# A change to a kernel

A Trainium2 kernel in raw Bass. Each change is traced through the code before it is run; then its result is given, and at the end why.

## The inputs

The reference program's inputs, by name, type and shape:

~~~text
dense_ctx: float32 [2048, 16]
ids: int32 [2048, 32]
tbl_0: float32 [125000, 16]
tbl_1: float32 [12500, 16]
tbl_2: float32 [1000, 16]
tbl_3: float32 [1250, 16]
tbl_4: float32 [12500, 16]
tbl_5: float32 [1000, 16]
tbl_6: float32 [1250, 16]
tbl_7: float32 [12500, 16]
tbl_8: float32 [1250, 16]
tbl_9: float32 [12500, 16]
tbl_10: float32 [1250, 16]
tbl_11: float32 [1250, 16]
tbl_12: float32 [1250, 16]
tbl_13: float32 [125000, 16]
tbl_14: float32 [1250, 16]
tbl_15: float32 [12500, 16]
tbl_16: float32 [12500, 16]
tbl_17: float32 [125000, 16]
tbl_18: float32 [12500, 16]
tbl_19: float32 [1250, 16]
tbl_20: float32 [1000, 16]
tbl_21: float32 [12500, 16]
tbl_22: float32 [1000, 16]
tbl_23: float32 [125000, 16]
tbl_24: float32 [12500, 16]
tbl_25: float32 [125000, 16]
tbl_26: float32 [12500, 16]
tbl_27: float32 [1250, 16]
tbl_28: float32 [12500, 16]
tbl_29: float32 [1000, 16]
tbl_30: float32 [125000, 16]
tbl_31: float32 [125000, 16]
W_top1: float32 [208, 512]
b_top1: float32 [512]
W_top2: float32 [512, 256]
b_top2: float32 [256]
W_top3: float32 [256, 1]
L0_rec_W0: float32 [32, 32, 64]
L0_rec_W1: float32 [32, 64, 64]
L0_rec_W2: float32 [32, 64, 64]
~~~

## The kernel

This version passes the check below. Parts that the changes do not touch are left out, as marked.

~~~python
import concourse.bass as bass
from concourse import mybir
from contextlib import ExitStack
F32 = mybir.dt.float32
I32 = mybir.dt.int32
ALU = mybir.AluOpType
ACT = mybir.ActivationFunctionType
AX = mybir.AxisListType
P = 128
B, M, D, H = 2048, 32, 16, 64
NLAYER = 3
TILES = B // P
STEPS = 2 * TILES
CH = 512
DC = CH // P
COLS = 2 * CH
QUAD = 32
FB = 8
WIN = 8
ROWS = P + FB
ROWS_DMAS = 5
DRAM_STEPS = 4
A_TILES = 4
B_TILES = WIN - A_TILES
GROUPS = ((0, 2), (2, 2))
NA, NB_ = 3, 2
POOL_TILES = {1: (0, 2), 2: (4, 4)}
POOL_SLOT = {1: 4, 2: 0}
SLOT_TILES = 2
NSLOT = 4
SLOTS = {0: (("c", 0, 2), ("c", 2, 2)),
         1: (("x", 0, 2), ("x", 2, 2), ("x", 4, 2), ("x", 6, 2), ("s", 2, 2), ("s", 4, 2), ("s", 6, 2)),
         2: (("x", 0, 2), ("x", 2, 2), ("x", 4, 2), ("x", 6, 2), ("s", 0, 2), ("s", 2, 2))}
X_SLOTS = 4
TURN_IN_FIRST = {1: (1, 2)}
TURN_SLOT = {2: 5, 4: 3, 6: 1}
TURN_IN_SECOND = {s: (s // 2 + 1, TURN_SLOT.get(s, 0)) for s in range(2, STEPS - 2, 2)}
AHEAD = 8
IDS = 4
F1, F2 = 512, 256
NB = B // CH
ORDER = [(0, 0), (0, 1)]
for _s in range(STEPS + 1):
    ORDER += [(1, _s)] if _s < STEPS else []
    ORDER += [(0, _s + 1)] if 1 <= _s < STEPS - 1 else []
    ORDER += [(2, _s - 1)] if _s >= 1 else []
RUN = {run: n for n, run in enumerate(ORDER)}
FIRST_SLOT = {run: sum(len(SLOTS[layer]) for layer, _ in ORDER[:n]) for n, run in enumerate(ORDER)}
def x_slots_end(layer, s):
    return FIRST_SLOT[layer, s] + X_SLOTS
def slots_end(layer, s):
    return FIRST_SLOT[layer, s] + len(SLOTS[layer])
def turned(s):
    return 1 + sum(at <= s for at in TURN_IN_FIRST) + sum(at < s for at in TURN_IN_SECOND)
def gathers_issued(s):
    return min(M * TILES, M // 2 * (s + 5) + min(AHEAD, max(0, 2 * (s - 3))))
def row_field(r):
    return r % FB + FB * (r // QUAD % (M // FB))
PARTNER_BLOCKS = tuple((g, lo, hi, shift) for g in range(P // QUAD)
                       for lo, hi, shift in ((0, g, 0), (g, P // QUAD, 1)) if lo < hi)
SINGLE_BLOCKS = tuple((g, i, i + 1, int(i >= g)) for g in range(P // QUAD) for i in range(QUAD // FB))
PATTERN_COPIES = 3 * (P // QUAD) - 1
SECOND_TILE_LEAD = 20
def partner_row(p):
    g, i, u = p // QUAD, p // FB % (QUAD // FB), p % FB
    return QUAD * i + FB + u - (i >= g)
def cin(nc, dense_t, ids, tables, w_top1, b_top1, w_top2, b_top2, w_top3, w0_pair, w0_swap,
        w0_own, w1, w2, rows_dram, z_dram, out):
    ctx = ExitStack()
    with ctx:
        def sb(name, shape, dt=F32):
            return ctx.enter_context(nc.sbuf_tensor(name, shape, dt))
        def ps(name, shape):
            return ctx.enter_context(nc.psum_tensor(name, shape, F32))
        def sem(name):
            return ctx.enter_context(nc.semaphore(name))
# ... lines 77 to 83 left out
        rep_b = [sb(f"rep_b{n}", [P, B_TILES, COLS]) for n in range(NB_)]
        slots = [sb(f"slot{n}", [P, 2, SLOT_TILES, CH]) for n in range(NSLOT)]
        pool_prod = {layer: sb(f"pool_prod{layer}", [P, 2, n, CH]) for layer, (_, n) in POOL_TILES.items()}
        x_sb = {layer: sb(f"x_sb{layer}", [P, 2, CH]) for layer in (1, 2)}
        s_sb = {layer: sb(f"s_sb{layer}", [P, 2, CH]) for layer in (1, 2)}
        relu01 = sb("relu01", [P, P, D])
        relu2 = sb("relu2", [P, P, D])
        z01 = sb("z01", [P, P])
        z2 = sb("z2", [P, P])
        w0_sb = sb("w0_sb", [P, A_TILES, H])
        w0_own_sb = sb("w0_own_sb", [M, H])
        w12_sb = [sb(f"w{n}_sb", [P, 2 * WIN, H]) for n in (1, 2)]
        b1_sb = sb("b1_sb", [P, F1 // P])
        b2_sb = sb("b2_sb", [P, F2 // P])
        wt3 = sb("wt3", [P, F2 // P])
        w0_swap_sb = relu2[:, :, :].rearrange("p b d -> p (b d)")[:, 0:A_TILES * H]\
            .rearrange("p (t k) -> p t k", k=H)
        flat = [rep_a[n][:, :, :].rearrange("p a b -> p (a b)") for n in range(NA)]
        z_all = flat[2][:, 0:2 * B].rearrange("p (l n) -> p l n", l=2)
        flat_b = rep_b[0][:, :, :].rearrange("p a b -> p (a b)")
        wt1 = [flat_b[:, F1 * n:F1 * (n + 1)] for n in range(2)]
        wt2 = flat_b[:, 2 * F1:2 * F1 + 4 * F2].rearrange("p (t n) -> p t n", t=F1 // P)
        h1 = [flat[n // 2][:, 2 * B // 2 * (n % 2):2 * B // 2 * (n % 2 + 1)].rearrange("p (t c) -> p t c", t=F1 // P)
              for n in range(NB)]
        h2 = [pool_prod[2][:, :, :, :].rearrange("p c t n -> p (c t) n")[:, 2 * n:2 * n + 2, :] for n in range(NB)]
        y_sb = x_sb[1][:, 0, :]
        acc = [ps(f"acc{n}", [P, CH]) for n in range(2)]
        x_ps = ps("x_ps", [P, 2, CH])
        s_ps = ps("s_ps", [P, 2, CH])
        tr = ps("tr", [P, 2, CH])
# ... lines 114 to 117 left out
        partner_e = [flat[2][:, (ROWS + P * h) * half_d:(ROWS + P * (h + 1)) * half_d] for h in range(2)]
        def halves(bank):
            return [bank[:, c, :] for c in range(2)]
        tile_banks = [halves(x_ps), [bank[:, :] for bank in acc]] * 2
        squares1 = relu2[0:M, :, :].rearrange("p b d -> p (b d)")[:, COLS:2 * COLS]\
            .rearrange("p (c n) -> p c n", c=2)
        squares_of = [squares1 if s == 1 else squares for s in range(STEPS)]
        mlp_banks = [bank[:, c, :] for bank in (tr, x_ps, s_ps) for c in range(2)]
        ids_in = [sem(f"ids_in{n}") for n in range(IDS)]
        weights_in = sem("weights_in")
        w0_in = sem("w0_in")
# ... lines 129 to 142 left out
        slot_full = sem("slot_full")
        slot_used = sem("slot_used")
        pool_full = {layer: sem(f"pool_full{layer}") for layer in (1, 2)}
        pool_used = {layer: sem(f"pool_used{layer}") for layer in (1, 2)}
# ... lines 147 to 151 left out
        relu2_kept = sem("relu2_kept")
        z01_summed = sem("z01_summed")
        z2_summed = sem("z2_summed")
        z01_stored = sem("z01_stored")
        z2_stored = sem("z2_stored")
        mlp_in = sem("mlp_in")
        wt2_in = sem("wt2_in")
        z_early_in = sem("z_early_in")
        z_late_in = sem("z_late_in")
        mlp_full = sem("mlp_full")
        mlp_out = sem("mlp_out")
        y_stored = sem("y_stored")
        block = ctx.enter_context(nc.Block())
        def rep_tiles(s, t, n):
            if t < A_TILES:
                return rep_a[s % NA][:, t:t + n, :].rearrange("p t (c n) -> p c t n", c=2)
            return rep_b[s % NB_][:, t - A_TILES:t - A_TILES + n, :].rearrange("p t (c n) -> p c t n", c=2)
        def partner_rows(s, lo, hi, shift):
            return bass.AP(tensor=rows_dram.tensor,
                           offset=(ROWS * (s % DRAM_STEPS) + QUAD * lo + FB - shift) * COLS,
                           ap=[[QUAD * COLS, hi - lo], [COLS, FB], [1, COLS]])
# ... lines 173 to 183 left out
        def _(sp):
            def load_ids(i):
                if i >= IDS:
                    sp.wait_ge(gathered[i % 2], 16 * M * ((i - IDS) // 2 + 1))
                sp.dma_start(ids_sb[:, i % IDS, :], ids[bass.ts(i, P), :]).then_inc(ids_in[i % IDS], 16)
            def store_rows(s):
                if s >= DRAM_STEPS:
                    at = s - DRAM_STEPS
                    if at >= 2:
                        sp.wait_ge(partner_in, partner_total[at])
                    for g in range(len(GROUPS)):
                        sp.wait_ge(rep_a_in[at % NA][g], 16 * (at // NA + 1))
                        sp.wait_ge(rep_b_in[at % NB_][g], 16 * (at // NB_ + 1))
                sp.wait_ge(x0t_ready, s // 2 + 1)
                of = x0t[:, s % 2, :, :]
                for n in range(QUAD // FB):
                    sp.dma_start(bass.AP(tensor=rows_dram.tensor,
                                         offset=(ROWS * (s % DRAM_STEPS) + FB * n) * COLS,
                                         ap=[[P, H], [QUAD * COLS, M // FB], [1, P]]), of).then_inc(rows_stored[s % 2], 16)
                sp.dma_start(bass.AP(tensor=rows_dram.tensor, offset=(ROWS * (s % DRAM_STEPS) + P) * COLS,
                                     ap=[[P, H], [1, P]]), of[:, 0, :]).then_inc(rows_stored[s % 2], 16)
            def windows(s, t, n):
                return bass.AP(tensor=rows_dram.tensor, offset=(ROWS * (s % DRAM_STEPS) + t) * COLS,
                               ap=[[COLS, P], [COLS, n], [1, COLS]])
            def load_a(s, g):
                t, n = GROUPS[g]
                if s == 2:
                    sp.wait_ge(partner_shown, 2)
                elif s >= NA:
                    sp.wait_ge(slot_full, x_slots_end(2, s - NA) + g + 1)
                sp.dma_start(rep_a[s % NA][:, t:t + n, :], windows(s, t, n)).then_inc(rep_a_in[s % NA][g], 16)
            def load_b(s):
                for g, (t, n) in enumerate(GROUPS):
                    sp.dma_start(rep_b[s % NB_][:, t:t + n, :], windows(s, A_TILES + t, n))\
                        .then_inc(rep_b_in[s % NB_][g], 16)
            def load_partner(s):
                sp.wait_ge(rows_stored[s % 2], 16 * ROWS_DMAS * (s // 2 + 1))
                if s > 2:
                    sp.wait_ge(partner_shown, s)
                    sp.wait_ge(squared, s)
                for g, lo, hi, shift in SINGLE_BLOCKS:
                    sp.dma_start(partner[QUAD * g + FB * lo:QUAD * g + FB * hi, :, :]
                                 .rearrange("p c n -> p (c n)"), partner_rows(s, lo, hi, shift))\
                        .then_inc(partner_in, 16)
            def turned_rows(i, ahead_of_b=None):
                store_rows(2 * i)
                if ahead_of_b is not None:
                    sp.wait_ge(slot_full, x_slots_end(2, ahead_of_b - 2))
                    sp.wait_ge(pool_full[2], ahead_of_b - 1)
                    load_b(ahead_of_b)
                sp.wait_ge(rows_stored[0], 16 * ROWS_DMAS * (i + 1))
                if ahead_of_b is not None:
                    load_partner(2 * i)
                for g in range(len(GROUPS)):
                    load_a(2 * i, g)
                if ahead_of_b is None:
                    load_partner(2 * i)
                store_rows(2 * i + 1)
            def store_z01(i):
                sp.wait_ge(z01_summed, i + 1)
                sp.dma_start(z_dram[0, :, bass.ts(i, P)], z01[:, :]).then_inc(z01_stored, 16)
            def store_z2(j):
                sp.wait_ge(z2_summed, j + 1)
                for half in range(2):
                    sp.dma_start(z_dram[1, 0:H, bass.ts(2 * j + half, P)], z2[H * half:H * half + H, :])\
                        .then_inc(z2_stored, 16)
            for i in range(IDS):
                load_ids(i)
            sp.dma_start(w0_sb[:, :, :], w0_pair).then_inc(w0_in, 16)
            sp.dma_start(w0_swap_sb, w0_swap).then_inc(w0_in, 16)
            sp.dma_start(w0_own_sb[:, :], w0_own).then_inc(w0_in, 16)
            for n, w in enumerate((w1, w2)):
                sp.dma_start(w12_sb[n][:, :, :], w).then_inc(weights_in, 16)
            sp.dma_start(b1_sb[:, :], b_top1.rearrange("(t p) -> p t", p=P),
                         allow_slow_non_contiguous=True).then_inc(weights_in, 16)
            sp.dma_start(b2_sb[:, :], b_top2.rearrange("(t p) -> p t", p=P),
                         allow_slow_non_contiguous=True).then_inc(weights_in, 16)
            sp.dma_start(wt3[:, :], w_top3.rearrange("(t p) o -> p (t o)", p=P),
                         allow_slow_non_contiguous=True).then_inc(weights_in, 16)
            store_rows(1)
            store_rows(0)
# ... lines 265 to 270 left out
            for s in range(1, STEPS - 1):
                if s in TURN_IN_FIRST:
                    turned_rows(TURN_IN_FIRST[s][0])
                if s % 2 == 1 and s + 2 < STEPS:
                    load_partner(s + 2)
                if s % 2 == 0:
                    store_z01(s // 2 - 1)
                if s % 4 == 1 and s >= 5:
                    store_z2((s - 5) // 4)
                if TURN_IN_SECOND.get(s, (0, 1))[1] == 0:
                    turned_rows(TURN_IN_SECOND[s][0], s + 1)
                else:
                    sp.wait_ge(slot_full, x_slots_end(2, s - 1))
                    sp.wait_ge(pool_full[2], s)
                    load_b(s + 1)
# ... lines 286 to 289 left out
                        load_a(s + 2, g)
                if s % 2 == 1 and s // 2 + IDS < TILES:
                    load_ids(s // 2 + IDS)
            sp.wait_ge(slot_full, slots_end(2, STEPS - 3))
            sp.dma_start(z_all[H:H + D, 1, :], dense_t).then_inc(mlp_in, 16)
            early = 3 * CH
            sp.wait_ge(z01_stored, 16 * early // P)
            sp.wait_ge(z2_stored, 16 * early // P)
            sp.dma_start(z_all[:, 0, 0:early], z_dram[0, :, 0:early]).then_inc(z_early_in, 16)
            sp.dma_start(z_all[0:H, 1, 0:early], z_dram[1, 0:H, 0:early]).then_inc(z_early_in, 16)
            sp.wait_ge(slot_full, x_slots_end(2, STEPS - 2))
            sp.wait_ge(pool_full[2], STEPS - 1)
            sp.dma_start(wt1[0], w_top1[0:2 * H, :]).then_inc(mlp_in, 16)
            sp.dma_start(wt1[1][0:H + D, :], w_top1[2 * H:, :]).then_inc(mlp_in, 16)
            sp.dma_start(wt2, w_top2.rearrange("(t p) n -> p t n", p=P)).then_inc(wt2_in, 16)
            store_z01(TILES - 1)
            sp.wait_ge(z01_stored, 16 * TILES)
            sp.dma_start(z_all[:, 0, early:], z_dram[0, :, early:]).then_inc(z_late_in, 16)
            store_z2(TILES // 2 - 1)
            sp.wait_ge(z2_stored, 16 * TILES)
            sp.dma_start(z_all[0:H, 1, early:], z_dram[1, 0:H, early:]).then_inc(z_late_in, 16)
            sp.wait_ge(mlp_out, NB * (F1 // P + F2 // P) + 1)
            sp.dma_start(out.rearrange("(n c) o -> n (c o)", c=CH), y_sb[0:P:P // NB, :]).then_inc(y_stored, 16)
            sp.wait_ge(y_stored, 16)
        @block.gpsimd
        def _(pool):
            def gather(i, ms):
                pool.wait_ge(ids_in[i % IDS], 16 * (i // IDS + 1))
                if i >= 2:
                    pool.wait_ge(transposed, i - 1)
                if i == 2:
                    pool.wait_ge(rows_spread, M // FB + 1)
                    for h in range(2):
                        pool.wait_ge(partner_spread[h], PATTERN_COPIES)
                for m in ms:
                    nc.gpsimd.indirect_dma_start(
                        emb[i % 2][:, m, :], None, tables[m][:, :],
                        bass.IndirectOffsetOnAxis(ap=ids_sb[:, i % IDS, m:m + 1], axis=0),
                    ).then_inc(gathered[i % 2], 16)
            def gathers(lo, hi):
                for i in range(lo // M, (hi + M - 1) // M):
                    gather(i, range(max(lo - M * i, 0), min(hi - M * i, M)))
            def products(layer, s):
                t, n = POOL_TILES[layer]
                if layer == 1:
                    pool.wait_ge(rep_a_in[s % NA][0], 16 * (s // NA + 1))
                else:
                    for g in range(len(GROUPS)):
                        pool.wait_ge(rep_b_in[s % NB_][g], 16 * (s // NB_ + 1))
                pool.wait_ge(s_kept[layer], s + 1)
                if s > 0:
                    pool.wait_ge(pool_used[layer], s)
                nc.gpsimd.tensor_tensor(
                    pool_prod[layer][:, :, :, :],
                    s_sb[layer][:, :, :].unsqueeze(2).broadcast_to([P, 2, n, CH]),
                    rep_tiles(s, t, n), ALU.mult).then_inc(pool_full[layer], 1)
            nc.gpsimd.memset(ident[:, :], 0.0).then_inc(ident_made, 1)
            pool.wait_ge(ident_made, 1)
            nc.gpsimd.affine_select(out=ident[:, :], in_=ident[:, :], compare_op=ALU.not_equal, fill=1.0,
                                    base=0, pattern=[[-1, P]], channel_multiplier=1).then_inc(ident_made, 1)
            gather(0, range(M))
            gather(1, range(SECOND_TILE_LEAD))
            products(1, 0)
            gather(1, range(SECOND_TILE_LEAD, M))
            for s in range(STEPS):
                if s < 3:
                    products(1, s + 1)
                products(2, s)
                if s >= 3 and s + 1 < STEPS:
                    products(1, s + 1)
                gathers(gathers_issued(s - 1), gathers_issued(s))
        @block.vector
        def _(dve):
            def product(layer, s, k):
                n = FIRST_SLOT[layer, s] + k
                of, t, width = SLOTS[layer][k]
                if n >= NSLOT:
                    dve.wait_ge(slot_used, n - NSLOT + 1)
                if of == "c":
                    dve.wait_ge(partner_shown, s + 1)
                    if s < 2:
                        dve.wait_ge(squared, s + 1)
                    dve.wait_ge(rep_a_in[s % NA][k], 16 * (s // NA + 1))
                    x = partner_ps[s]
                elif of == "x":
                    if layer == 1 and t >= A_TILES:
                        dve.wait_ge(rep_b_in[s % NB_][(t - A_TILES) // 2], 16 * (s // NB_ + 1))
                    dve.wait_ge(x_ready[layer], s + 1)
                    x = x_ps
                else:
                    dve.wait_ge(s_ready[layer], s + 1)
                    x = s_ps
                nc.vector.tensor_tensor(slots[n % NSLOT][:, :, 0:width, :],
                                        x[:, :, :].unsqueeze(2).broadcast_to([P, 2, width, CH]),
                                        rep_tiles(s, t, width), ALU.mult).then_inc(slot_full, 1)
            def sum01(i):
                dve.wait_ge(relu01_kept[0], 2 * i + 2)
                dve.wait_ge(relu01_kept[1], 2 * i + 2)
                if i > 0:
                    dve.wait_ge(z01_stored, 16 * i)
                nc.vector.tensor_reduce(z01[:, :], relu01[:, :, :], AX.X, ALU.add).then_inc(z01_summed, 1)
            def sum2(j):
                dve.wait_ge(relu2_kept, 4 * j + 4)
                if j > 0:
                    dve.wait_ge(z2_stored, 32 * j)
                nc.vector.tensor_reduce(z2[:, :], relu2[:, :, :], AX.X, ALU.add).then_inc(z2_summed, 1)
            dve.wait_ge(gathered[0], 16 * M)
            evens = emb[0][:, :, 0:D:2]
            by_row = rows_e.rearrange("p (r e) -> p r e", e=half_d)
            for n in range(QUAD // FB):
                nc.vector.tensor_copy(by_row[:, 0:P, :].rearrange("p (j n u) e -> p j n u e", n=QUAD // FB, u=FB)
                                      [:, :, n, :, :],
                                      evens.rearrange("p (j u) e -> p j u e", u=FB)).then_inc(rows_spread, 1)
            nc.vector.tensor_copy(by_row[:, P:ROWS, :], evens[:, 0:FB, :]).then_inc(rows_spread, 1)
            spread_partner(nc.vector.tensor_copy, 1, range(P // QUAD))
            dve.wait_ge(w0_in, 16 * 3)
            nc.vector.tensor_tensor(w0_sb[:, :, :], w0_sb[:, :, :], w0_swap_sb, ALU.add).then_inc(w0_summed, 1)
            for s in range(2):
                for k in range(len(SLOTS[0])):
# ... lines 409 to 428 left out
        def _(pe):
            def transpose(i, after):
                pe.wait_ge(gathered[i % 2], 16 * M * (i // 2 + 1))
                if i > 0:
                    pe.wait_ge(slot_full, slots_end(0, after))
                of = emb[i % 2][:, :, :].rearrange("p m d -> p (m d)")
                for j in range(M // FB):
                    for half in range(2):
                        last = nc.tensor.transpose(tr[0:H, half, P * j:P * (j + 1)],
                                                   of[:, P * j + half:P * (j + 1):2], ident[:, :])
                last.then_inc(transposed, 1)
            def turn_rows(of, at, banks):
                for k in range(half_d):
                    last = nc.tensor.transpose(banks[k // DC][:, P * (k % DC):P * (k % DC + 1)],
                                               of[:, at * half_d + k:(at + P - 1) * half_d + k + 1:half_d], ident[:, :])
                return last
            def pair_tile(bank, weight, moving, start, stop):
                for c in range(2):
                    last = nc.tensor.matmul(bank[H * c:H * c + H, :], weight, moving[:, c, :],
                                            start=start, stop=stop)
                return last
            def take_bank(layer, s):
                n = RUN[layer, s]
                if n >= 2:
                    earlier, at = ORDER[n - 2]
                    if earlier < 2:
                        pe.wait_ge(x_kept[earlier + 1], at + 1)
                    else:
                        pe.wait_ge(relu2_kept, at + 1)
                return acc[n % 2]
            def layer_of(layer, s, turn=(None, None), after=0):
                bank = take_bank(layer, s)
                weights = w12_sb[layer - 1] if layer else w0_sb
                first = True
                if layer == 0:
                    pe.wait_ge(squared, s + 1)
                    pair_tile(bank, w0_own_sb[:, :], squares_of[s], True, False)
                    first = False
                for k, (of, t, width) in enumerate(SLOTS[layer]):
                    if k == turn[1]:
                        transpose(turn[0], after)
                    if layer and k == POOL_SLOT[layer]:
                        tp, n = POOL_TILES[layer]
                        pe.wait_ge(pool_full[layer], s + 1)
                        for j in range(n):
                            last = pair_tile(bank, weights[:, WIN + tp + j, :], pool_prod[layer][:, :, j, :],
                                             first, False)
                            first = False
                        last.then_inc(pool_used[layer], 1)
                    at = FIRST_SLOT[layer, s] + k
                    pe.wait_ge(slot_full, at + 1)
                    for j in range(width):
                        w = t + j + (WIN if of == "s" else 0)
                        last = pair_tile(bank, weights[:, w, :], slots[at % NSLOT][:, :, j, :], first,
                                         (k, j) == (len(SLOTS[layer]) - 1, width - 1))
                        first = False
                    last.then_inc(slot_used, 1)
            pe.wait_ge(ident_made, 2)
            transpose(0, 0)
            pe.wait_ge(rows_spread, M // FB + 1)
            for t in range(2):
                turn_rows(rows_e, t, tile_banks[t]).then_inc(tile_shown, 1)
            pe.wait_ge(partner_spread[0], PATTERN_COPIES)
            turn_rows(partner_e[0], 0, halves(s_ps)).then_inc(partner_shown, 1)
            for t in range(2, A_TILES):
                pe.wait_ge(rep_a_in[0][0], 8 * (t - 1))
                turn_rows(rows_e, t, tile_banks[t]).then_inc(tile_shown, 1)
            pe.wait_ge(partner_spread[1], PATTERN_COPIES)
            pe.wait_ge(x0t_ready, 1)
            turn_rows(partner_e[1], 0, halves(tr)).then_inc(partner_shown, 1)
            pe.wait_ge(rep_a_in[0][1], 16)
            pe.wait_ge(w0_summed, 1)
            layer_of(0, 0)
            layer_of(0, 1)
            pe.wait_ge(weights_in, 16 * 5)
            for s in range(STEPS + 1):
                if s < STEPS:
                    layer_of(1, s, TURN_IN_FIRST.get(s, (None, None)), s)
                if 1 <= s < STEPS - 1:
                    layer_of(0, s + 1)
                if s >= 1:
                    layer_of(2, s - 1, TURN_IN_SECOND.get(s, (None, None)), s + 1)
            pe.wait_ge(mlp_in, 16 * 3)
            pe.wait_ge(z_early_in, 32)
            u = 0
            nbank = len(mlp_banks)
            for n in range(NB):
                cols = slice(CH * n, CH * (n + 1))
                if n == NB - 1:
                    pe.wait_ge(z_late_in, 32)
                for t in range(F1 // P):
                    if u >= nbank:
                        pe.wait_ge(mlp_out, u - nbank + 1)
                    nc.tensor.matmul(mlp_banks[u % nbank], wt1[0][:, P * t:P * (t + 1)], z_all[:, 0, cols],
                                     start=True, stop=False)
                    nc.tensor.matmul(mlp_banks[u % nbank], wt1[1][0:H + D, P * t:P * (t + 1)],
                                     z_all[0:H + D, 1, cols], start=False, stop=True).then_inc(mlp_full, 1)
                    u += 1
            pe.wait_ge(wt2_in, 16)
            for n in range(NB):
                for t in range(F2 // P):
                    pe.wait_ge(mlp_out, max(u - nbank + 1, (n + 1) * (F1 // P)))
                    for q in range(F1 // P):
                        last = nc.tensor.matmul(mlp_banks[u % nbank], wt2[:, q, P * t:P * (t + 1)], h1[n][:, q, :],
                                                start=(q == 0), stop=(q == F1 // P - 1))
                    last.then_inc(mlp_full, 1)
                    u += 1
            pe.wait_ge(mlp_out, u)
            for q in range(F2 // P):
                for n in range(NB):
                    last = nc.tensor.matmul(mlp_banks[0][32 * n:32 * n + 1, :], wt3[:, q:q + 1],
                                            h2[n][:, q, :], start=(q == 0), stop=(q == F2 // P - 1))
            last.then_inc(mlp_full, 1)
        @block.scalar
        def _(act):
            def take_x0t(i):
                act.wait_ge(transposed, i + 1)
                if i > 0:
                    for half in range(2):
                        act.wait_ge(rows_stored[half], 16 * ROWS_DMAS * i)
                nc.scalar.activation(x0t[:, :, :, :].rearrange("p h j b -> p h (j b)"), tr[0:H, :, :], ACT.Copy)\
                    .then_inc(x0t_ready, 1)
            def keep_tile(t):
                act.wait_ge(tile_shown, t + 1)
                for c in range(2):
                    nc.scalar.activation(rep_a[0][:, t, CH * c:CH * (c + 1)], tile_banks[t][c],
                                         ACT.Copy).then_inc(rep_a_in[0][t // 2], 4)
            def show_partner(s):
                act.wait_ge(partner_in, partner_total[s])
                act.wait_ge(x0t_ready, turned(s - 1))
                act.wait_ge(slot_full, slots_end(0, s - 1))
                nc.scalar.activation(partner_ps[s][:, :, :], partner[:, :, :], ACT.Copy).then_inc(partner_shown, 1)
            def square(s):
                if s < 2:
                    act.wait_ge(partner_shown, s + 1)
                else:
                    act.wait_ge(partner_in, partner_total[s])
                if s >= 2:
                    act.wait_ge(slot_used, FIRST_SLOT[0, s - 1] + 1)
                if s == 1:
                    act.wait_ge(w0_summed, 1)
                nc.scalar.activation(squares_of[s], partner_ps[s][0:M, :, :] if s < 2 else partner[0:M, :, :],
                                     ACT.Square).then_inc(squared, 1)
            def keep_x(layer, s):
                act.wait_ge(slot_used, slots_end(layer - 1, s))
                if layer == 2:
                    act.wait_ge(pool_used[1], s + 1)
                if s > 0:
                    act.wait_ge(x_ready[layer], s)
                    act.wait_ge(s_kept[layer], s)
                    act.wait_ge(relu01_kept[layer - 1], s)
                bank = acc[RUN[layer - 1, s] % 2]
                for c in range(2):
                    for half in range(2):
                        last = nc.scalar.activation(x_sb[layer][H * half:H * half + H, c, :],
                                                    bank[H * c:H * c + H, :], ACT.Relu)
                last.then_inc(x_kept[layer], 1)
            def keep_s(layer, s):
                act.wait_ge(x_kept[layer], s + 1)
                if s > 0:
                    act.wait_ge(pool_full[layer], s)
                    act.wait_ge(s_ready[layer], s)
                for quad in range(P // QUAD):
                    of = QUAD * (quad ^ 1)
                    last = nc.scalar.activation(s_sb[layer][QUAD * quad:QUAD * (quad + 1), :, :],
                                                x_sb[layer][of:of + QUAD, :, :], ACT.Copy)
                last.then_inc(s_kept[layer], 1)
            def show_x(layer, s, after):
                act.wait_ge(x_kept[layer], s + 1)
                if after is not None:
                    act.wait_ge(slot_full, x_slots_end(*after))
                nc.scalar.activation(x_ps[:, :, :], x_sb[layer][:, :, :], ACT.Copy).then_inc(x_ready[layer], 1)
            def show_s(layer, s, after):
                act.wait_ge(s_kept[layer], s + 1)
                if after is not None:
                    act.wait_ge(slot_full, slots_end(*after))
                nc.scalar.activation(s_ps[:, :, :], s_sb[layer][:, :, :], ACT.Copy).then_inc(s_ready[layer], 1)
            def keep_relu01(layer, s):
                act.wait_ge(x_kept[layer + 1], s + 1)
                if layer == 0 and s % 2 == 0 and s > 0:
                    act.wait_ge(z01_summed, s // 2)
                d = 2 * (s % 2) * DC
                nc.scalar.activation(
                    relu01[H * layer:H * layer + H, :, d:d + 2 * DC].rearrange("k b d -> k d b"),
                    x_sb[layer + 1][0:H, :, :].rearrange("k c (d b) -> k (c d) b", d=DC), ACT.Copy)\
                    .then_inc(relu01_kept[layer], 1)
            def keep_relu2(s):
                half = s // 2 % 2
                act.wait_ge(slot_used, slots_end(2, s))
                if s % 4 == 0 and s > 0:
                    act.wait_ge(z2_summed, s // 4)
                elif s == 0:
                    act.wait_ge(w0_summed, 1)
                bank = acc[RUN[2, s] % 2]
                for c in range(2):
                    d = (2 * (s % 2) + c) * DC
                    last = nc.scalar.activation(
                        relu2[H * half:H * half + H, :, d:d + DC].rearrange("k b d -> k d b"),
                        bank[H * c:H * c + H, :].rearrange("k (d b) -> k d b", d=DC), ACT.Relu)
                last.then_inc(relu2_kept, 1)
            act.wait_ge(gathered[0], 16 * M)
            spread_partner(lambda to, of: nc.scalar.activation(to, of, ACT.Copy), 0, (0, 1))
# ... lines 631 to 651 left out
            for s in range(1, STEPS + 1):
# ... lines 653 to 661 left out
                if s < STEPS:
                    keep_x(2, s)
                    keep_s(2, s)
                if TURN_IN_SECOND.get(s, (0, 1))[1] == 0:
                    take_x0t(TURN_IN_SECOND[s][0])
                if s + 1 < STEPS:
                    keep_x(1, s + 1)
# ... lines 669 to 678 left out
                    keep_relu01(1, s)
                if s + 1 < STEPS:
                    show_s(1, s + 1, (2, s - 1))
            keep_relu2(STEPS - 1)
            act.wait_ge(weights_in, 16 * 5)
            act.wait_ge(pool_used[2], STEPS)
            u = 0
            for bias, hidden, width in ((b1_sb, h1, F1), (b2_sb, h2, F2)):
                for n in range(NB):
                    for t in range(width // P):
                        act.wait_ge(mlp_full, u + 1)
                        nc.scalar.activation(hidden[n][:, t, :], mlp_banks[u % len(mlp_banks)], ACT.Relu,
                                             bias=bias[:, t:t + 1]).then_inc(mlp_out, 1)
                        u += 1
            act.wait_ge(mlp_full, u + 1)
            for n in range(NB):
                last = nc.scalar.activation(y_sb[32 * n:32 * n + 1, :], mlp_banks[0][32 * n:32 * n + 1, :], ACT.Copy)
            last.then_inc(mlp_out, 1)
def kernel(**inputs):
    import numpy as np
    import concourse.bacc as bacc
# ... lines 700 to 704 left out
    first, both = {}, np.zeros((P, A_TILES, 2), np.int64)
# ... lines 706 to 714 left out
    of = np.concatenate([as_is, swapped], axis=1)
# ... lines 716 to 727 left out
    args = {k: nc.dram_tensor(f"in_{k}", a.shape, mb.dt.from_np(a.dtype), kind="ExternalInput").ap()
            for k, a in named.items()}
    rows_dram = nc.dram_tensor("rows_dram", (DRAM_STEPS, ROWS, COLS), mb.dt.float32, kind="Internal").ap()
    z_dram = nc.dram_tensor("z_dram", (2, P, B), mb.dt.float32, kind="Internal").ap()
    out = nc.dram_tensor("out_y", (B, 1), mb.dt.float32, kind="ExternalOutput").ap()
    cin(nc, args["dense_t"], args["ids"], [args[f"tbl_{n}"] for n in range(M)], args["W_top1"],
        args["b_top1"], args["W_top2"], args["b_top2"], args["W_top3"], args["w0_pair"], args["w0_swap"],
        args["w0_own"], args["W1"], args["W2"], rows_dram, z_dram, out)
    r = run_bass_kernel_spmd(nc, [{f"in_{k}": a for k, a in named.items()}], core_ids=[0])
    return r.results[0]["out_y"]
~~~

## The check

Each version is built for the chip and then run in the instruction-level simulator with its race detector on. The run must end, and the outputs must be finite and agree with the reference within bounds. A version can fail by a data race, a semaphore race, a deadlock, NaN or inf, wrong values, a read of memory that it has not written, or a refusal by the build. The simulator fills memory that was never written with NaN and refuses most reads of bytes that still belong to an earlier tile.

## Change 1, to the kernel above

~~~diff
--- before.py
+++ after.py
@@ -38,7 +38,10 @@
 AHEAD = 8
 IDS = 4
 F1, F2 = 512, 256
-NB = B // CH
+NC = 2 * P
+SUBS = B // NC
+MLP1 = {4 * n + 5: n for n in range(SUBS - 1)}
+MLP2 = {4 * n + 7: n for n in range(SUBS - 1)}
 ORDER = [(0, 0), (0, 1)]
 for _s in range(STEPS + 1):
     ORDER += [(1, _s)] if _s < STEPS else []
@@ -54,6 +57,10 @@
     return 1 + sum(at <= s for at in TURN_IN_FIRST) + sum(at < s for at in TURN_IN_SECOND)
 def gathers_issued(s):
     return min(M * TILES, M // 2 * (s + 5) + min(AHEAD, max(0, 2 * (s - 3))))
+def first_units(n):
+    return 7 * n - min(n, 1) + F1 // P
+def second_units(n):
+    return 7 * (n + 1) - 1
 def row_field(r):
     return r % FB + FB * (r // QUAD % (M // FB))
 PARTNER_BLOCKS = tuple((g, lo, hi, shift) for g in range(P // QUAD)
@@ -65,7 +72,7 @@
     g, i, u = p // QUAD, p // FB % (QUAD // FB), p % FB
     return QUAD * i + FB + u - (i >= g)
 def cin(nc, dense_t, ids, tables, w_top1, b_top1, w_top2, b_top2, w_top3, w0_pair, w0_swap,
-        w0_own, w1, w2, rows_dram, z_dram, out):
+        w0_own, w1, w2, rows_dram, out):
     ctx = ExitStack()
     with ctx:
         def sb(name, shape, dt=F32):
@@ -88,7 +95,11 @@
         s_sb = {layer: sb(f"s_sb{layer}", [P, 2, CH]) for layer in (1, 2)}
         relu01 = sb("relu01", [P, P, D])
         relu2 = sb("relu2", [P, P, D])
-        z01 = sb("z01", [P, P])
+        z_sub = sb("z_sub", [P, 2, NC])
+        h1 = sb("h1", [P, F1 // P, NC])
+        h2 = sb("h2", [P, F2 // P, NC])
+        y_sb = sb("y_sb", [1, NC])
+        wt_sb = sb("wt_sb", [P, 2 * F1])
         z2 = sb("z2", [P, P])
         w0_sb = sb("w0_sb", [P, A_TILES, H])
         w0_own_sb = sb("w0_own_sb", [M, H])
@@ -99,14 +110,9 @@
         w0_swap_sb = relu2[:, :, :].rearrange("p b d -> p (b d)")[:, 0:A_TILES * H]\
             .rearrange("p (t k) -> p t k", k=H)
         flat = [rep_a[n][:, :, :].rearrange("p a b -> p (a b)") for n in range(NA)]
-        z_all = flat[2][:, 0:2 * B].rearrange("p (l n) -> p l n", l=2)
-        flat_b = rep_b[0][:, :, :].rearrange("p a b -> p (a b)")
-        wt1 = [flat_b[:, F1 * n:F1 * (n + 1)] for n in range(2)]
-        wt2 = flat_b[:, 2 * F1:2 * F1 + 4 * F2].rearrange("p (t n) -> p t n", t=F1 // P)
-        h1 = [flat[n // 2][:, 2 * B // 2 * (n % 2):2 * B // 2 * (n % 2 + 1)].rearrange("p (t c) -> p t c", t=F1 // P)
-              for n in range(NB)]
-        h2 = [pool_prod[2][:, :, :, :].rearrange("p c t n -> p (c t) n")[:, 2 * n:2 * n + 2, :] for n in range(NB)]
-        y_sb = x_sb[1][:, 0, :]
+        wt1 = [wt_sb[:, F1 * n:F1 * (n + 1)] for n in range(2)]
+        wt2 = wt_sb[:, :].rearrange("p (t n) -> p t n", t=F1 // P)
+        wt2_last = rep_b[0][:, :, :].rearrange("p a b -> p (a b)")[:, 0:4 * F2].rearrange("p (t n) -> p t n", t=F1 // P)
         acc = [ps(f"acc{n}", [P, CH]) for n in range(2)]
         x_ps = ps("x_ps", [P, 2, CH])
         s_ps = ps("s_ps", [P, 2, CH])
@@ -122,7 +128,6 @@
         squares1 = relu2[0:M, :, :].rearrange("p b d -> p (b d)")[:, COLS:2 * COLS]\
             .rearrange("p (c n) -> p c n", c=2)
         squares_of = [squares1 if s == 1 else squares for s in range(STEPS)]
-        mlp_banks = [bank[:, c, :] for bank in (tr, x_ps, s_ps) for c in range(2)]
         ids_in = [sem(f"ids_in{n}") for n in range(IDS)]
         weights_in = sem("weights_in")
         w0_in = sem("w0_in")
@@ -152,12 +157,10 @@
         relu2_kept = sem("relu2_kept")
         z01_summed = sem("z01_summed")
         z2_summed = sem("z2_summed")
-        z01_stored = sem("z01_stored")
-        z2_stored = sem("z2_stored")
-        mlp_in = sem("mlp_in")
+        z2_moved = sem("z2_moved")
+        dense_in = sem("dense_in")
+        wt1_in = sem("wt1_in")
         wt2_in = sem("wt2_in")
-        z_early_in = sem("z_early_in")
-        z_late_in = sem("z_late_in")
         mlp_full = sem("mlp_full")
         mlp_out = sem("mlp_out")
         y_stored = sem("y_stored")
@@ -239,14 +242,18 @@
                 if ahead_of_b is None:
                     load_partner(2 * i)
                 store_rows(2 * i + 1)
-            def store_z01(i):
-                sp.wait_ge(z01_summed, i + 1)
-                sp.dma_start(z_dram[0, :, bass.ts(i, P)], z01[:, :]).then_inc(z01_stored, 16)
-            def store_z2(j):
-                sp.wait_ge(z2_summed, j + 1)
-                for half in range(2):
-                    sp.dma_start(z_dram[1, 0:H, bass.ts(2 * j + half, P)], z2[H * half:H * half + H, :])\
-                        .then_inc(z2_stored, 16)
+            def load_first_weights(n):
+                if n > 0:
+                    sp.wait_ge(mlp_full, second_units(n - 1))
+                sp.dma_start(z_sub[H:H + D, 1, :], dense_t[:, bass.ts(n, NC)]).then_inc(dense_in, 16)
+                sp.dma_start(wt1[0], w_top1[0:2 * H, :]).then_inc(wt1_in, 16)
+                sp.dma_start(wt1[1][0:H + D, :], w_top1[2 * H:, :]).then_inc(wt1_in, 16)
+            def load_second_weights(n):
+                sp.wait_ge(mlp_full, first_units(n))
+                sp.dma_start(wt2, w_top2.rearrange("(t p) n -> p t n", p=P)).then_inc(wt2_in, 16)
+            def store_y(n):
+                sp.wait_ge(mlp_out, second_units(n + 1) if n < SUBS - 1 else second_units(n) + 1)
+                sp.dma_start(out.rearrange("(n c) o -> n (c o)", c=NC)[n:n + 1, :], y_sb[:, :]).then_inc(y_stored, 16)
             for i in range(IDS):
                 load_ids(i)
             sp.dma_start(w0_sb[:, :, :], w0_pair).then_inc(w0_in, 16)
@@ -273,10 +280,12 @@
                     turned_rows(TURN_IN_FIRST[s][0])
                 if s % 2 == 1 and s + 2 < STEPS:
                     load_partner(s + 2)
-                if s % 2 == 0:
-                    store_z01(s // 2 - 1)
-                if s % 4 == 1 and s >= 5:
-                    store_z2((s - 5) // 4)
+                if s % 4 == 0:
+                    load_first_weights(s // 4 - 1)
+                    if s >= 12:
+                        store_y(s // 4 - 3)
+                elif s % 2 == 0 and s >= 6:
+                    load_second_weights((s - 6) // 4)
                 if TURN_IN_SECOND.get(s, (0, 1))[1] == 0:
                     turned_rows(TURN_IN_SECOND[s][0], s + 1)
                 else:
@@ -290,27 +299,13 @@
                         load_a(s + 2, g)
                 if s % 2 == 1 and s // 2 + IDS < TILES:
                     load_ids(s // 2 + IDS)
-            sp.wait_ge(slot_full, slots_end(2, STEPS - 3))
-            sp.dma_start(z_all[H:H + D, 1, :], dense_t).then_inc(mlp_in, 16)
-            early = 3 * CH
-            sp.wait_ge(z01_stored, 16 * early // P)
-            sp.wait_ge(z2_stored, 16 * early // P)
-            sp.dma_start(z_all[:, 0, 0:early], z_dram[0, :, 0:early]).then_inc(z_early_in, 16)
-            sp.dma_start(z_all[0:H, 1, 0:early], z_dram[1, 0:H, 0:early]).then_inc(z_early_in, 16)
             sp.wait_ge(slot_full, x_slots_end(2, STEPS - 2))
             sp.wait_ge(pool_full[2], STEPS - 1)
-            sp.dma_start(wt1[0], w_top1[0:2 * H, :]).then_inc(mlp_in, 16)
-            sp.dma_start(wt1[1][0:H + D, :], w_top1[2 * H:, :]).then_inc(mlp_in, 16)
-            sp.dma_start(wt2, w_top2.rearrange("(t p) n -> p t n", p=P)).then_inc(wt2_in, 16)
-            store_z01(TILES - 1)
-            sp.wait_ge(z01_stored, 16 * TILES)
-            sp.dma_start(z_all[:, 0, early:], z_dram[0, :, early:]).then_inc(z_late_in, 16)
-            store_z2(TILES // 2 - 1)
-            sp.wait_ge(z2_stored, 16 * TILES)
-            sp.dma_start(z_all[0:H, 1, early:], z_dram[1, 0:H, early:]).then_inc(z_late_in, 16)
-            sp.wait_ge(mlp_out, NB * (F1 // P + F2 // P) + 1)
-            sp.dma_start(out.rearrange("(n c) o -> n (c o)", c=CH), y_sb[0:P:P // NB, :]).then_inc(y_stored, 16)
-            sp.wait_ge(y_stored, 16)
+            sp.dma_start(wt2_last, w_top2.rearrange("(t p) n -> p t n", p=P)).then_inc(wt2_in, 16)
+            load_first_weights(SUBS - 1)
+            for n in range(SUBS - 3, SUBS):
+                store_y(n)
+            sp.wait_ge(y_stored, 16 * SUBS)
         @block.gpsimd
         def _(pool):
             def gather(i, ms):
@@ -385,13 +380,13 @@
             def sum01(i):
                 dve.wait_ge(relu01_kept[0], 2 * i + 2)
                 dve.wait_ge(relu01_kept[1], 2 * i + 2)
-                if i > 0:
-                    dve.wait_ge(z01_stored, 16 * i)
-                nc.vector.tensor_reduce(z01[:, :], relu01[:, :, :], AX.X, ALU.add).then_inc(z01_summed, 1)
+                if i >= 2:
+                    dve.wait_ge(mlp_full, first_units(i // 2 - 1))
+                nc.vector.tensor_reduce(z_sub[:, 0, bass.ts(i % 2, P)], relu01[:, :, :], AX.X, ALU.add).then_inc(z01_summed, 1)
             def sum2(j):
                 dve.wait_ge(relu2_kept, 4 * j + 4)
                 if j > 0:
-                    dve.wait_ge(z2_stored, 32 * j)
+                    dve.wait_ge(z2_moved, 2 * j)
                 nc.vector.tensor_reduce(z2[:, :], relu2[:, :, :], AX.X, ALU.add).then_inc(z2_summed, 1)
             dve.wait_ge(gathered[0], 16 * M)
             evens = emb[0][:, :, 0:D:2]
@@ -456,6 +451,32 @@
                     else:
                         pe.wait_ge(relu2_kept, at + 1)
                 return acc[n % 2]
+            def first_hidden(n, c):
+                if c == 0:
+                    pe.wait_ge(z01_summed, 2 * n + 2)
+                    pe.wait_ge(z2_moved, 2 * n + 2)
+                    pe.wait_ge(dense_in, 16 * (n + 1))
+                    pe.wait_ge(wt1_in, 32 * (n + 1))
+                for half in range(2):
+                    of = P * (2 * c + half)
+                    bank = tr[:, c, bass.ts(half, NC)]
+                    nc.tensor.matmul(bank, wt1[0][:, of:of + P], z_sub[:, 0, :], start=True, stop=False)
+                    nc.tensor.matmul(bank, wt1[1][0:H + D, of:of + P], z_sub[0:H + D, 1, :], start=False, stop=True)\
+                        .then_inc(mlp_full, 1)
+            def second_hidden(n, c):
+                pe.wait_ge(mlp_out, first_units(n))
+                pe.wait_ge(wt2_in, 16 * (n + 1))
+                of = wt2_last if n == SUBS - 1 else wt2
+                for q in range(F1 // P):
+                    last = nc.tensor.matmul(tr[:, c, 0:NC], of[:, q, P * c:P * (c + 1)], h1[:, q, :],
+                                            start=(q == 0), stop=(q == F1 // P - 1))
+                last.then_inc(mlp_full, 1)
+            def to_y(n):
+                pe.wait_ge(mlp_out, second_units(n))
+                for q in range(F2 // P):
+                    last = nc.tensor.matmul(tr[0:1, 1, NC:2 * NC], wt3[:, q:q + 1], h2[:, q, :],
+                                            start=(q == 0), stop=(q == F2 // P - 1))
+                last.then_inc(mlp_full, 1)
             def layer_of(layer, s, turn=(None, None), after=0):
                 bank = take_bank(layer, s)
                 weights = w12_sb[layer - 1] if layer else w0_sb
@@ -465,6 +486,17 @@
                     pair_tile(bank, w0_own_sb[:, :], squares_of[s], True, False)
                     first = False
                 for k, (of, t, width) in enumerate(SLOTS[layer]):
+                    if layer == 2 and k in (1, 3):
+                        if after == 0:
+                            pass
+                        elif after - 1 in MLP1:
+                            pe.wait_ge(slot_full, slots_end(0, min(after, STEPS - 1)))
+                            first_hidden(MLP1[after - 1], k // 2)
+                        elif after - 1 in MLP2:
+                            pe.wait_ge(slot_full, slots_end(0, min(after, STEPS - 1)))
+                            if k == 1 and MLP2[after - 1] > 0:
+                                to_y(MLP2[after - 1] - 1)
+                            second_hidden(MLP2[after - 1], k // 2)
                     if k == turn[1]:
                         transpose(turn[0], after)
                     if layer and k == POOL_SLOT[layer]:
@@ -508,37 +540,13 @@
                     layer_of(0, s + 1)
                 if s >= 1:
                     layer_of(2, s - 1, TURN_IN_SECOND.get(s, (None, None)), s + 1)
-            pe.wait_ge(mlp_in, 16 * 3)
-            pe.wait_ge(z_early_in, 32)
-            u = 0
-            nbank = len(mlp_banks)
-            for n in range(NB):
-                cols = slice(CH * n, CH * (n + 1))
-                if n == NB - 1:
-                    pe.wait_ge(z_late_in, 32)
-                for t in range(F1 // P):
-                    if u >= nbank:
-                        pe.wait_ge(mlp_out, u - nbank + 1)
-                    nc.tensor.matmul(mlp_banks[u % nbank], wt1[0][:, P * t:P * (t + 1)], z_all[:, 0, cols],
-                                     start=True, stop=False)
-                    nc.tensor.matmul(mlp_banks[u % nbank], wt1[1][0:H + D, P * t:P * (t + 1)],
-                                     z_all[0:H + D, 1, cols], start=False, stop=True).then_inc(mlp_full, 1)
-                    u += 1
-            pe.wait_ge(wt2_in, 16)
-            for n in range(NB):
-                for t in range(F2 // P):
-                    pe.wait_ge(mlp_out, max(u - nbank + 1, (n + 1) * (F1 // P)))
-                    for q in range(F1 // P):
-                        last = nc.tensor.matmul(mlp_banks[u % nbank], wt2[:, q, P * t:P * (t + 1)], h1[n][:, q, :],
-                                                start=(q == 0), stop=(q == F1 // P - 1))
-                    last.then_inc(mlp_full, 1)
-                    u += 1
-            pe.wait_ge(mlp_out, u)
-            for q in range(F2 // P):
-                for n in range(NB):
-                    last = nc.tensor.matmul(mlp_banks[0][32 * n:32 * n + 1, :], wt3[:, q:q + 1],
-                                            h2[n][:, q, :], start=(q == 0), stop=(q == F2 // P - 1))
-            last.then_inc(mlp_full, 1)
+            last_sub = SUBS - 1
+            for c in range(2):
+                first_hidden(last_sub, c)
+            to_y(last_sub - 1)
+            for c in range(2):
+                second_hidden(last_sub, c)
+            to_y(last_sub)
         @block.scalar
         def _(act):
             def take_x0t(i):
@@ -557,6 +565,10 @@
                 act.wait_ge(partner_in, partner_total[s])
                 act.wait_ge(x0t_ready, turned(s - 1))
                 act.wait_ge(slot_full, slots_end(0, s - 1))
+                if s - 2 in MLP1:
+                    act.wait_ge(mlp_out, first_units(MLP1[s - 2]))
+                elif s - 2 in MLP2:
+                    act.wait_ge(mlp_out, second_units(MLP2[s - 2]))
                 nc.scalar.activation(partner_ps[s][:, :, :], partner[:, :, :], ACT.Copy).then_inc(partner_shown, 1)
             def square(s):
                 if s < 2:
@@ -612,6 +624,30 @@
                     relu01[H * layer:H * layer + H, :, d:d + 2 * DC].rearrange("k b d -> k d b"),
                     x_sb[layer + 1][0:H, :, :].rearrange("k c (d b) -> k (c d) b", d=DC), ACT.Copy)\
                     .then_inc(relu01_kept[layer], 1)
+            def move_z2(n):
+                act.wait_ge(z2_summed, n + 1)
+                if n > 0:
+                    act.wait_ge(mlp_full, first_units(n - 1))
+                for half in range(2):
+                    nc.scalar.activation(z_sub[0:H, 1, bass.ts(half, P)], z2[H * half:H * half + H, :], ACT.Copy)\
+                        .then_inc(z2_moved, 1)
+            def keep_h1(n):
+                act.wait_ge(mlp_full, first_units(n))
+                for t in range(F1 // P):
+                    nc.scalar.activation(h1[:, t, :], tr[:, t // 2, bass.ts(t % 2, NC)], ACT.Relu,
+                                         bias=b1_sb[:, t:t + 1]).then_inc(mlp_out, 1)
+            def keep_y(units):
+                act.wait_ge(mlp_full, units)
+                if units > second_units(1):
+                    act.wait_ge(y_stored, 16 * (units // 7 - 1))
+                nc.scalar.activation(y_sb[:, :], tr[0:1, 1, NC:2 * NC], ACT.Copy).then_inc(mlp_out, 1)
+            def keep_h2(n):
+                act.wait_ge(mlp_full, second_units(n))
+                if n > 0:
+                    keep_y(second_units(n))
+                for t in range(F2 // P):
+                    nc.scalar.activation(h2[:, t, :], tr[:, t, 0:NC], ACT.Relu, bias=b2_sb[:, t:t + 1])\
+                        .then_inc(mlp_out, 1)
             def keep_relu2(s):
                 half = s // 2 % 2
                 act.wait_ge(slot_used, slots_end(2, s))
@@ -662,6 +698,8 @@
                 if s < STEPS:
                     keep_x(2, s)
                     keep_s(2, s)
+                if s in MLP1:
+                    move_z2(MLP1[s])
                 if TURN_IN_SECOND.get(s, (0, 1))[1] == 0:
                     take_x0t(TURN_IN_SECOND[s][0])
                 if s + 1 < STEPS:
@@ -679,21 +717,17 @@
                     keep_relu01(1, s)
                 if s + 1 < STEPS:
                     show_s(1, s + 1, (2, s - 1))
+                if s == min(MLP1):
+                    act.wait_ge(weights_in, 16 * 5)
+                if s in MLP1:
+                    keep_h1(MLP1[s])
+                elif s in MLP2:
+                    keep_h2(MLP2[s])
             keep_relu2(STEPS - 1)
-            act.wait_ge(weights_in, 16 * 5)
-            act.wait_ge(pool_used[2], STEPS)
-            u = 0
-            for bias, hidden, width in ((b1_sb, h1, F1), (b2_sb, h2, F2)):
-                for n in range(NB):
-                    for t in range(width // P):
-                        act.wait_ge(mlp_full, u + 1)
-                        nc.scalar.activation(hidden[n][:, t, :], mlp_banks[u % len(mlp_banks)], ACT.Relu,
-                                             bias=bias[:, t:t + 1]).then_inc(mlp_out, 1)
-                        u += 1
-            act.wait_ge(mlp_full, u + 1)
-            for n in range(NB):
-                last = nc.scalar.activation(y_sb[32 * n:32 * n + 1, :], mlp_banks[0][32 * n:32 * n + 1, :], ACT.Copy)
-            last.then_inc(mlp_out, 1)
+            move_z2(SUBS - 1)
+            keep_h1(SUBS - 1)
+            keep_h2(SUBS - 1)
+            keep_y(second_units(SUBS - 1) + 1)
 def kernel(**inputs):
     import numpy as np
     import concourse.bacc as bacc
@@ -728,10 +762,9 @@
     args = {k: nc.dram_tensor(f"in_{k}", a.shape, mb.dt.from_np(a.dtype), kind="ExternalInput").ap()
             for k, a in named.items()}
     rows_dram = nc.dram_tensor("rows_dram", (DRAM_STEPS, ROWS, COLS), mb.dt.float32, kind="Internal").ap()
-    z_dram = nc.dram_tensor("z_dram", (2, P, B), mb.dt.float32, kind="Internal").ap()
     out = nc.dram_tensor("out_y", (B, 1), mb.dt.float32, kind="ExternalOutput").ap()
     cin(nc, args["dense_t"], args["ids"], [args[f"tbl_{n}"] for n in range(M)], args["W_top1"],
         args["b_top1"], args["W_top2"], args["b_top2"], args["W_top3"], args["w0_pair"], args["w0_swap"],
-        args["w0_own"], args["W1"], args["W2"], rows_dram, z_dram, out)
+        args["w0_own"], args["W1"], args["W2"], rows_dram, out)
     r = run_bass_kernel_spmd(nc, [{f"in_{k}": a for k, a in named.items()}], core_ids=[0])
     return r.results[0]["out_y"]
~~~

### Trace

1. Hunks in order.
 - Constants: NC=256, SUBS=8, MLP1={5:0,…,29:6}, MLP2={7:0,…,31:6}; `first_units`, `second_units`.
 - Buffers: new `z_sub`, `h1`, `h2`, `y_sb`, `wt_sb`; `wt2_last` aliases `rep_b[0]`; `z01`, `z_all` and `mlp_banks` go, and the MLP now uses PSUM `tr`.
 - Semaphores: `z2_moved`, `dense_in`, `wt1_in` replace the stored/early/late ones.
 - SP: `load_first_weights`, `load_second_weights`, `store_y`, and a new tail.
 - DVE: `sum01` writes `z_sub`; both sums get new waits.
 - PE: `first_hidden`, `second_hidden`, `to_y` inside layer 2 and in a tail.
 - ACT: `move_z2`, `keep_h1`, `keep_y`, `keep_h2`, extra waits in `show_partner`.
 - `z_dram` is removed.

2. Do the counts agree? `mlp_full`: first_hidden(0) gives 4, second_hidden(0) 6, first_hidden(1) 10, to_y(0) 11, second_hidden(1) 13. The formulas give 4, 6, 10, 13. At the end, second_units(6)=48, first_hidden(7) reaches 52, to_y(6) 53, second_hidden(7) 55, to_y(7) 56. `mlp_out` follows the same totals: 4, 6, 10, keep_y 11, h2 13, and finally 48, 52, 53, 55, 56. The counts close.

3. `z_sub`: can a new tile overwrite one still being multiplied? sum01(2) waits `first_units(0)`=4 and move_z2(1) waits the same. The dense load for n=1 waits `second_units(0)`=6, which is later still. Each first_hidden waits `z01_summed`, `z2_moved`, `dense_in` and `wt1_in` at totals for n. Bytes H:H+D come from the dense DMA, 0:H from the two halves of `move_z2`. The rows read are all written.

4. `z2`: sum2(j) waits `z2_moved` 2j, which covers both halves of move_z2(j-1). Closed. `h1` is rewritten after first_units(n), which PE reaches after second_hidden(n-1). `h2` is rewritten after second_units(n), which comes after to_y(n-1). Both close on PE's program order; the skill page on PSUM states that matmuls complete in it.

5. `wt_sb`: wt2 (4×256 floats) covers all 1024 floats of wt1. load_second(n) waits first_units(n), load_first(n) waits second_units(n-1). Closed.

6. `tr` in the loop. Take s=5: PE's layer_of(2,4) has after=6 and waits slots_end(0,6), so partner 6 has been read. Tiles 0 and 1 of h1 go to bank 0, tiles 2 and 3 to bank 1. `show_partner(7)` waits `mlp_out` 4. At s=7, slots_end(0,8) comes first, and `show_partner(9)` waits 6. Transposes sit at even s only. At s=11, to_y(0) writes `tr[0:1,1,256:512]`, then second_hidden(1) writes `tr[:,c,0:256]`. A second `start=True` in the bank clears bits, not data, and the first group is finished (the Trainium skill's PSUM page). `show_partner(13)` waits 13, which includes keep_y. This closes, provided `show_partner(s+2)` follows keep_h1(s) on ACT; its call is in omitted lines of kernel.

7. Does PE's k=1 wait on `z2_moved` deadlock? At s=5 ACT's move_z2(0) needs sum2(0), whose position on DVE is left out. If it came after all six (2,4) products, slot reuse would block it. The printed lines do not decide it.

8. `y_sb`: keep_y at 20 waits y_stored 16, at 27 waits 32, at 55 waits 96, at 56 waits 112. store_y(0) comes at SP s=12 after mlp_out 13, store_y(4) at s=28, the remaining three in the tail. Each reuse follows the earlier store. Closed.

9. `wt2_in`: load_second(6) at SP s=30 raises 96 to 112. wt2_last is then issued after x_slots_end(2,30) and pool_full[2] 31. Is the first DMA known complete by then? DVE's slot k=3 of (2,30) needs only slot_used up to FIRST_SLOT[2,30], so PE can still stand at k=1 before `pe.wait_ge(wt2_in, 112)`. No wait of SP on `wt2_in` stands between the two. The Trainium skill's DMA page says two DMAs in flight sharing one semaphore can satisfy a wait early. In time the first load has a head start; whether SP's other waits order the two increments is not traced here, so this stays a doubt. The memory of wt2_last itself is sound: the s slots of (2,30) read rep_a.

10. PE tail, traced with numbers: `first_hidden(7,0)`, `first_hidden(7,1)`, `to_y(6)`, `second_hidden(7,·)`, `to_y(7)`. Entry waits `z2_moved` 16; ACT issues move_z2(7) after keep_h2(6), so old `tr` contents have been read.
 - first_hidden(7,1), half=1, writes tile 3 to `tr[:,1,256:512]` and brings mlp_full to 52.
 - ACT's keep_h1(7) waits for that 52 and then reads four tiles, the last being `tr[:,1,256:512]`, raising mlp_out from 48 to 52.
 - PE goes straight to to_y(6), whose only wait is `pe.wait_ge(mlp_out, second_units(n))` = 48. keep_h2(6) already met it before move_z2(7).
 - to_y(6) writes `tr[0:1,1,NC:2*NC]`, which is partition 0 of tile 3.

11. Does anything else hold to_y(6) back? Inside the loop, show_partner's mlp_out wait and the slot_full wait stood between keep_h1 and the next to_y. The tail has neither. second_hidden(7) waits 52, but it is issued after to_y(6). So the write of partition 0 and the ACT read of the same bytes are unordered. ACT cannot start before matmul 52 finishes, and PE needs only two 256-column matmuls, so the write lands before or during ACT's read. Bank 1, quadrant 0 is also shared with the tile 2 read, which is a bank collision by the PSUM page.

12. The remaining tail: second_hidden(7) writes after 52 and to_y(7) waits 55, which includes keep_y for y(6). Both close.

13. Weighing: step 10 is an unordered write against a read on every schedule, with overlap nearly forced by timing. Step 9 is an open doubt about semaphore order and comes earlier. Step 7 is undecidable from the printed lines. Forecast: a data race on `tr` between to_y(6) and keep_h1(7), with the shared `wt2_in` as second candidate.

Verdict before the run: it fails with a data race (chance of passing: 5 in 100).

### Result

The version failed with a data race.

~~~text
PsumBankConflict: PSUM bank conflict (core 0): Activation READ(tr) and the earlier PE WRITE(tr) both use PSUM bank 7, partitions 0-31, and nothing orders them: the earlier instruction is PE instruction #2678 and engine Activation is only synchronized with PE instructions through #2676.
Prior Instruction I-8389 :  PE Matmult out=[dt.float32@tr_set+768:[[1024, 1], [1, 256]]] in=[dt.float32@h2_set+256:[[512, 128], [1, 256]], dt.float32@wt3_set+1:[[2, 128], [1, 1]]] start_tensor_calc=False stop_tensor_calc=True tile_size=(128, 32) tile_position=(0, 0)  update:S[mlp_full]++1
Current Instruction I-10441 : ACT Activation out=[dt.float32@h1_set+512:[[1024, 128], [1, 256]]] in=[dt.float32@tr_set+512:[[1024, 128], [1, 256]], dt.float32@b1_sb_set+2:[[4, 128], [1, 1]], 1, 0] func=ActivationFunctionType.Relu  update:S[mlp_out]++1
~~~

## Trying a fix

Steps 10 and 11: PE #2678 is `to_y(6)`, Activation's read at `tr+512` is tile 2 of `keep_h1(7)`, synchronized only through #2676. The tail needs a wait for `mlp_out` 52. For step 9's doubt, SP also waits for load 6's `wt2_in` before it issues `wt2_last`'s load.

~~~diff
--- before.py
+++ after.py
@@ -302,4 +302,5 @@
             sp.wait_ge(slot_full, x_slots_end(2, STEPS - 2))
             sp.wait_ge(pool_full[2], STEPS - 1)
+            sp.wait_ge(wt2_in, 16 * (SUBS - 1))
             sp.dma_start(wt2_last, w_top2.rearrange("(t p) n -> p t n", p=P)).then_inc(wt2_in, 16)
             load_first_weights(SUBS - 1)
@@ -544,4 +545,5 @@
             for c in range(2):
                 first_hidden(last_sub, c)
+            pe.wait_ge(mlp_out, first_units(last_sub))
             to_y(last_sub - 1)
             for c in range(2):
~~~

`keep_h1(7)` needs only `mlp_full` 52, which PE has posted before the new wait, so its four reads end before `to_y(6)` writes and no cycle arises. SP's wait for `wt2_in` 112 counts loads already issued, and puts the last increment after those that PE's wait counts. The tail counts remain 53, 55 and 56. A fault hidden behind the first message remains possible, mainly in left-out lines. Chance of passing: 86 in 100.

The patched version passed the check.

The pass confirms that `pe.wait_ge(mlp_out, first_units(last_sub))` orders the reported pair; no chip ran it. It is a cure, and gives up the overlap of `to_y(6)` with `keep_h1(7)`.

The `wt2_in` wait only makes direct an order that SP's `slot_full` wait already gave: `load_b(31)` follows load 6 on SP's queue and the same engines, and DVE waits for it before the (2,30) products. It was not tested alone: the failing run's message names `tr` and not that semaphore.

## Why change 1 failed

The deciding rule is the PSUM page's: different engines must be kept apart per bank and 32-partition quadrant, not per byte. So tile t = 2 is already a conflict, at other columns than `to_y` writes.

Before the change, each reuse of a bank in the first two layers waited for `mlp_out` at `u - nbank + 1`, and the last layer waited for all `u` units, so ACT had finished with the bank first.

For `wt2_in`, an increment that a wait did not count is safe if it is ordered after that wait, or after the increments counted. For `wt2_last`'s load the failing version already has the second order, through `load_b(31)` behind load 6 on SP's queue and DVE's waits for it before `slot_full` reaches `x_slots_end(2, 30)`; the SP wait only makes it direct.

A chip would be harmed if the accesses overlap: the PSUM page gives `PSUM_COLLISION` and wrong read data. Also, `to_y` can overwrite partition 0 of tile t = 3 before its read or during it, since nothing orders the two (inferred, not run).

The trace in hindsight. Steps 10 and 11 decided it, with step 11 adding the tile 2 bank collision, which is the pair reported.

A statement in step 6 is false. It says "Transposes sit at even s only"; `TURN_IN_FIRST = {1: (1, 2)}` puts one at s = 1, before any MLP unit, so nothing changes.

Step 9's doubt about `wt2_in` was unfounded: `load_b(31)` follows load 6 on SP's queue, and SP's `slot_full` wait shows it complete before `wt2_last`'s load is issued; no run reported it. The pass answers step 7's deadlock doubt, which rested on left-out lines. Step 6's closure also rested on an omitted `show_partner` call.

To carry over. When work moved into a loop also gets a peeled tail, list the waits that ordered it only indirectly inside the loop, and check for each PSUM bank that the tail's next write is ordered after the last reader of any column in that bank and quadrant.
